# A change to a kernel

A Trainium2 kernel in raw Bass. Each change is traced through the code before it is run; then its result is given, and at the end why.

## The inputs

From the reference program:

~~~python
kernel_name = 'mk_adaln_ffn_d1_seqx_r4_c89a0a'
_drawn_inputs = setup_inputs
def setup_inputs(seed: int=0):
    np.random.seed(seed)
    _w = jnp.asarray
    def _rec_inputs():
        import jax
        import jax.numpy as jnp
        _rk = jax.random.key(seed)
        x = 7.22e-05 + 1 * jax.random.normal(jax.random.fold_in(_rk, 1), (16, 256, 512), jnp.float32)
        _lenS = 256 - jax.random.randint(jax.random.fold_in(_rk, 7), (16,), 0, max(1, 256 // 4) + 1, jnp.int32)
        _lenS2 = 256 - jax.random.randint(jax.random.fold_in(_rk, 8), (16,), 0, max(1, 256 // 4) + 1, jnp.int32)
        cond_2048 = jax.random.bernoulli(jax.random.fold_in(_rk, 11), 0.5063, (16, 512)).astype(jnp.float32)
        return (x, cond_2048)
    x, cond_2048 = _rec_inputs()
    def _L0_cond_setup():
        import jax, jax.numpy as jnp
        import numpy as np
        NH = 8
        NEG = -1e+30
        key = jax.random.key(seed)
        k1, k2, k3, k4 = jax.random.split(key, 4)
        B, D, T = (4, 256, 512)
        x = jax.random.normal(k1, (B, D, T), dtype=jnp.float32)
        mask = jax.random.randint(k2, (B, T), 0, 2).astype(jnp.float32)
        lim = float(np.sqrt(6.0 / (D + D)))
        Wq = jax.random.uniform(k3, (D, D), dtype=jnp.float32, minval=-lim, maxval=lim)
        Wo = jax.random.uniform(k4, (D, D), dtype=jnp.float32, minval=-lim, maxval=lim)
        return {'x': x, 'mask': mask, 'Wq': Wq, 'Wo': Wo}
    _L0_cond_all = _L0_cond_setup()
    _L0_cond_in = {k: v for k, v in _L0_cond_all.items() if k in ('Wq', 'Wo')}
    del _L0_cond_all
    def _L0_ffn_setup():
        import jax, jax.numpy as jnp
        import numpy as np
        B, S, D, I, E, K = (4, 256, 512, 256, 8, 2)
        key = jax.random.key(seed)
        ks = jax.random.split(key, 7)
        def w(k, shape, fan_in):
            return jax.random.normal(k, shape, dtype=jnp.float32) * fan_in ** (-0.5)
        return {'hidden_states': jax.random.normal(ks[0], (B, S, D), dtype=jnp.float32), 'router_w': w(ks[1], (D, E), D), 'gate_up_w': w(ks[2], (E, D, 2 * I), D), 'down_w': w(ks[3], (E, I, D), I), 'shared_gate_w': w(ks[4], (D, I), D), 'shared_up_w': w(ks[5], (D, I), D), 'shared_down_w': w(ks[6], (I, D), I)}
    _L0_ffn_all = _L0_ffn_setup()
    _L0_ffn_in = {k: v for k, v in _L0_ffn_all.items() if k in ('router_w', 'gate_up_w', 'down_w', 'shared_gate_w', 'shared_up_w', 'shared_down_w')}
    del _L0_ffn_all
    return {'x': x, 'cond_2048': cond_2048, 'L0_cond_Wq': _L0_cond_in['Wq'], 'L0_cond_Wo': _L0_cond_in['Wo'], 'L0_ffn_router_w': _L0_ffn_in['router_w'], 'L0_ffn_gate_up_w': _L0_ffn_in['gate_up_w'], 'L0_ffn_down_w': _L0_ffn_in['down_w'], 'L0_ffn_shared_gate_w': _L0_ffn_in['shared_gate_w'], 'L0_ffn_shared_up_w': _L0_ffn_in['shared_up_w'], 'L0_ffn_shared_down_w': _L0_ffn_in['shared_down_w']}
def setup_inputs(seed=0):
    import zlib
    import numpy as np
    out = dict(_drawn_inputs(seed))
    spreads = {}
    factors = {}
    for name, (base, spread) in spreads.items():
        noise = np.random.default_rng([zlib.crc32(name.encode()), seed]).standard_normal(out[name].shape)
        drawn = base * np.exp(spread * noise) if base else spread * noise
        out[name] = jnp.asarray(drawn.astype(out[name].dtype))
    for name, factor in factors.items():
        out[name] = (out[name] * factor).astype(out[name].dtype)
    return out
~~~

## The kernel

This version passes the check below. Parts that the changes do not touch are left out, as marked.

~~~python
from contextlib import ExitStack
import numpy as np
import concourse.bass as bass
from concourse import mybir
ALU = mybir.AluOpType
ACT = mybir.ActivationFunctionType
AX = mybir.AxisListType
F32 = mybir.dt.float32
F32R = mybir.dt.float32r
I32 = mybir.dt.int32
P = 128
BANK = 512
DK = 32
# ... lines 14 to 35 stand in the diff
    before = len(in_bank(MISC_SETUP, name))
    if kind != FIRST:
        before = before + len(in_bank(misc_list(FIRST), name)) + len(in_bank(misc_list(MIDDLE), name)) * (b - 1)
    return before + in_bank(misc_list(kind), name).index(name)
def setup_count(name):
    return in_bank(MISC_SETUP, name).index(name)
# ... lines 42 to 49 stand in the diff
    I = F2 // 2
    KD = D // P
    KT = T // P
    NQ = T // P
    G = D // P
    TOKENS = B * D
    TT = TOKENS // P
    SCALE = float(DK) ** -0.5
    assert T == BANK and KD == G == 2
    ctx = ExitStack()
    with ctx:
        def sb(name, shape, dt=F32):
            return ctx.enter_context(nc.sbuf_tensor(name, shape, dt))
        def sem(name):
            return ctx.enter_context(nc.semaphore(name))
        bank = [ctx.enter_context(nc.psum_tensor(f"bank{i}", [P, BANK], F32)) for i in range(8)]
        hidden = nc.dram_tensor("hidden_dram", [TOKENS, T], F32)
        ident = sb("ident", [P, P])
# ... lines 68 to 70 left out
        shared_loaded = sem("shared_loaded")
        attention = ExitStack()
        ctx.enter_context(attention)
        def sb(name, shape, dt=F32):
            return attention.enter_context(nc.sbuf_tensor(name, shape, dt))
        HPU = 4
# ... lines 77 to 101 stand in the diff
        row_max = [sb(f"row_max{g}", [P, NJ]) for g in range(G)]
        max_hi = sb("max_hi", [2 * NQ, P], F32R)
        max_lo = sb("max_lo", [2 * NQ, P], F32R)
        probsT = [sb(f"probsT{i}", [P, T]) for i in range(NPROB)]
# ... lines 106 to 108 left out
        ctxn = sb("ctxn", [P, G, T])
        hid = sb("hid", [P, KD, T])
        hidT = sb("hidT", [P, KD, KT, P])
        x_loaded = sem("x_loaded")
# ... lines 113 to 131 stand in the diff
        keys_written = sem("keys_written")
        probs_ready = sem("probs_ready")
        weighed = sem("weighed")
        ctx_copied = sem("ctx_copied")
        inv_ready = sem("inv_ready")
        hidden_stored = sem("hidden_stored")
        pool_waits_passed = sem("pool_waits_passed")
        sp_waits_passed = sem("sp_waits_passed")
# ... lines 140 to 145 left out
        def is_int(n, m):
            return isinstance(n, int) and n == m
        def tail(name):
            return tail_count(B, name)
        def four(m):
# ... lines 151 to 155 left out
        def _(sp):
            def load_max(b, g, two, name, count):
                i = BANK_OF[name]
                sp.wait_ge(emptied[i], count + 1)
# ... lines 160 to 162 left out
                        .then_inc(max_loaded[g], 16)
            def store_hidden(b, copied):
                for i in range(2):
                    sp.wait_ge(emptied[i], copied[i])
# ... lines 167 to 194 stand in the diff
            sp.wait_ge(hidden_stored, 16 * B + 16)
        @block.gpsimd
        def _(pool):
            nc.gpsimd.memset(ident[:, :], 0.0).then_inc(ident_cleared, 1)
# ... lines 199 to 244 stand in the diff
            def turn(dst, src, n=P):
                return nc.tensor.transpose(dst, src, ident[0:n, 0:n])
            def turn_blocks(dst, src, n):
                for k in range(n):
                    last = turn(dst[:, k * P:(k + 1) * P], src(k))
# ... lines 250 to 267 stand in the diff
            def turn_ctx(m, u, two):
                pe.wait_ge(ctx_copied, 2 * u + two + 1)
                return turn_blocks(m, lambda k: ctx_raw[two][:, k * P:(k + 1) * P], NQ)
            def turn_normed(m, name, count):
                pe.wait_ge(emptied[BANK_OF[name]], count)
                return turn_blocks(m, lambda k: ctx_nat[:, k, :, :].rearrange("p h d -> p (h d)"), NQ)
            def hidden_half(m, e, copied):
                pe.wait_ge(emptied[BANK_OF["prev_normed1"]], copied)
                for g in range(G):
                    last = nc.tensor.matmul(m[:, :], woT[:, g, e * P:(e + 1) * P], ctxn[:, g, :],
                                            start=(g == 0), stop=(g == G - 1))
                return last
            def turn_hidden(m, e, copied):
                pe.wait_ge(emptied[BANK_OF[f"prev_hid{e}"]], copied)
                return turn_blocks(m, lambda k: hid[:, e, k * P:(k + 1) * P], KT)
            def route(m, copied):
                for e in range(KD):
                    pe.wait_ge(emptied[BANK_OF[f"prev_hidT{e}"]], copied[e])
                    for k in range(KT):
                        last = nc.tensor.matmul(m[:, e * E:(e + 1) * E], hidT[:, e, k, :], router_sb[:, k, :],
                                                start=(k == 0), stop=(k == KT - 1))
                return last
            def use(name, count, f, *args):
                i = BANK_OF[name]
                if not is_int(count, 0):
                    pe.wait_ge(emptied[i], count)
                f(misc[i], *args).then_inc(written[i], 1)
            def use_misc(b, kind, slot):
                for name, s, _ in misc_list(kind):
# ... lines 297 to 300 left out
                    done = lambda n: misc_count(b, kind, n) + 1
                    job = {
                        "prev_ctx1_1": (turn_ctx, u - 1, 1), "ctx0_0": (turn_ctx, u, 0),
                        "ctx0_1": (turn_ctx, u, 1), "ctx1_0": (turn_ctx, u + 1, 0),
                        "max0_1": (turn_max, u, 0, 1), "max1_0": (turn_max, u + 1, 1, 0),
# ... lines 306 to 315 stand in the diff
                        elif "T" in name:
                            j = (turn_hidden, int(name[-1]), done(f"prev_hid{name[-1]}"))
                        else:
                            j = (hidden_half, int(name[-1]), done("prev_normed1"))
                    else:
                        j = job[name]
# ... lines 322 to 344 stand in the diff
                    pe.wait_ge(probs_ready, n - 1)
                nc.tensor.matmul(key_bank[j % 2][:, :], k_stack[g][0:K_ALL, h, k * P:(k + 1) * P],
                                 q_stack[g][0:K_ALL, h, :], start=True, stop=True).then_inc(keys_written, 1)
            def weigh(u, g, j):
                n = NJ * u + j
                two, k, h, half = head_and_block(j)
                pe.wait_ge(probs_ready, n + 1)
                if k == 0 and half == 0:
                    if not (isinstance(u, int) and 2 * u + two < 2):
                        pe.wait_ge(ctx_copied, 2 * u + two - 1)
                nc.tensor.matmul(ctx_bank[two][half * 64:half * 64 + 64, :], vals[g][:, k, h, :],
                                 probsT[j % NPROB][:, :], start=(k == 0), stop=(k == NQ - 1)).then_inc(weighed, 1)
            pe.wait_ge(ident_ready, 1)
            for i, name in enumerate(("wqT", "woT")):
                pe.wait_ge(weights_loaded[i], 16)
                last = None
                for k in range(KD):
                    for m in range(KD):
# ... lines 363 to 389 stand in the diff
                    u = 2 * b + g
# ... lines 391 to 400 stand in the diff
                    if s % GROUP_W == 1 and (kind != FIRST or s > 1):
                        for i in range(j - GROUP_W - 1, j - 1):
                            if i >= 0:
                                weigh(u, g, i)
# ... lines 405 to 416 left out
            use("tail_router", tail("tail_router"), route, [tail(f"tail_hidT{e}") + 1 for e in range(2)])
        @block.scalar
        def _(act):
            def empty(name, count, dst, view=lambda m: m[:, :]):
# ... lines 421 to 440 stand in the diff
                if not is_int(n, 0):
                    u2, g, two = max_place(n)
                    act.wait_ge(max_loaded[g], u2)
                nc.scalar.activation(max_hi[:, :], misc[i][0:2 * NQ, 0:P], ACT.Copy, scale=-1.0).then_inc(max_hi_ready, 1)
            def max_place(n):
                b, g, two = n
                return 64 * b + 32 * (two + 1), g, two
            def exp(n, j):
                act.wait_ge(keys_written, n + 1)
                if not (isinstance(n, int) and n < NPROB):
                    act.wait_ge(weighed, n - NPROB + 1)
                nc.scalar.activation(probsT[j % NPROB][:, :], key_bank[j % 2][:, :], ACT.Exp, scale=SCALE)\
                    .then_inc(probs_ready, 1)
            def copy_ctx(u, two):
                act.wait_ge(weighed, NJ * u + 2 * NQ * (two + 1))
                nc.scalar.activation(ctx_raw[two][:, :], ctx_bank[two][:, :], ACT.Copy).then_inc(ctx_copied, 1)
            def empty_misc(b, kind, slot):
                for name, s, _ in misc_list(kind):
# ... lines 459 to 468 stand in the diff
                        empty(name, c, ctxn[:, 0, :])
                    elif name == "prev_hid0":
                        act.wait_ge(hidden_stored, 16 * b)
                        empty(name, c, hid[:, 0, :])
# ... lines 473 to 477 left out
                        upper_max(name, c, (b, 0, 1))
                    elif name == "max1_1":
                        upper_max(name, c, (b, 1, 0))
                    elif name == "next_max0_0":
# ... lines 482 to 496 stand in the diff
                    g, j = divmod(s, NJ)
                    exp(NJ * (2 * b + g) + j, j)
                    if j == 1 and (kind != FIRST or g == 1):
                        copy_ctx(2 * b + g - 1, 1)
# ... lines 501 to 508 stand in the diff
            act.wait_ge(hidden_stored, 16 * B)
            empty("tail_hid0", tail("tail_hid0"), hid[:, 0, :])
            empty("tail_hidT0", tail("tail_hidT0"), hidT[:, 0, :, :], four)
        @block.vector
        def _(dve):
            def empty(name, count, dst, view=lambda m: m[:, :]):
# ... lines 515 to 520 stand in the diff
                nc.vector.tensor_reduce(row_max[g][:, c:c + 1], logit_bank[i % 2][:, :], AX.X, ALU.max)\
                    .then_inc(logits_reduced, 1)
            def lower_max(name, count, n):
                i = BANK_OF[name]
                dve.wait_ge(max_hi_ready, n + 1)
                nc.vector.scalar_tensor_tensor(out=max_lo[:, :], in0=misc[i][0:2 * NQ, 0:P], scalar=-1.0,
                                               in1=max_hi[:, :].bitcast(F32), op0=ALU.mult, op1=ALU.subtract)\
                    .then_inc(emptied[i], 1)
            def normalise(name, count, u, two):
# ... lines 530 to 532 left out
                dve.wait_ge(written[i], count + 1)
                nc.vector.reciprocal(inv_sum[two][:, :, :], v[:, :, :, DK]).then_inc(inv_ready, 1)
                dve.wait_ge(inv_ready, n + 1)
                nc.vector.tensor_tensor(ctx_nat[:, :, 2 * two:2 * two + 2, :], v[:, :, :, 0:DK],
                                        inv_sum[two][:, :, :].unsqueeze(3).broadcast_to([P, NQ, 2, DK]), ALU.mult)\
                    .then_inc(emptied[i], 1)
            def empty_misc(b, kind, slot):
                for name, s, _ in misc_list(kind):
# ... lines 541 to 548 stand in the diff
                    elif name == "prev_hidT1":
                        empty(name, c, hidT[:, 1, :, :], four)
                    elif name == "prev_router":
# ... lines 552 to 564 left out
                        normalise(name, c, 2 * b, 0)
                    elif name == "ctx0_1":
                        normalise(name, c, 2 * b, 1)
# ... lines 568 to 579 stand in the diff
            for i in range(5):
                reduce(0, 0, 1, i)
            def body(b, kind):
                for s in range(2 * NJ):
                    g, j = divmod(s, NJ)
                    u = 2 * b + g
                    du, two, i = logits_at(j)
# ... lines 587 to 591 left out
            dve.wait_ge(hidden_stored, 16 * B)
# ... lines 593 to 597 left out
        NT = -(-(2 * TOKENS + E * (P - 1)) // (2 * P)) * 2
        KI = I // P
        def sb(name, shape, dt=F32):
            return ctx.enter_context(nc.sbuf_tensor(name, shape, dt))
        gate_up_sb = sb("gate_up_sb", [P, E * KT, F2])
        down_sb = sb("down_sb", [P, E * KI, T])
        experts_loaded = sem("experts_loaded")
# ... lines 605 to 616 left out
        with routing:
# ... lines 618 to 674 left out
            def _(sp):
# ... lines 676 to 681 left out
            def _(pool):
# ... lines 683 to 698 left out
                for q in range(2 * TT // GROUP):
# ... lines 700 to 702 left out
                    for k, what in (0, token_no[:, t:t + GROUP]), (2, prob_lo[:, c, t:t + GROUP]):
                        last = nc.gpsimd.tensor_tensor(at_tile[q % 2][:, :, k, :], tile_hot[q % 2][:, :, :],
                                                       what.unsqueeze(2).broadcast_to(wide), ALU.mult)
                    last.then_inc(pool_parts_ready, 1)
            @block2.scalar
            def _(act):
                act.wait_ge(shared_loaded, 48)
                for hi, _, w in shared_parts:
                    nc.scalar.activation(hi[:, :, :], w[:, :, :], ACT.Copy).then_inc(shared_hi_ready, 1)
# ... lines 712 to 714 left out
            def _(pe):
# ... lines 716 to 720 left out
                for q in range(2 * TT // GROUP):
                    pe.wait_ge(tiles_ready, q + 1)
                    pe.wait_ge(pool_parts_ready, q + 1)
                    for k in range(GROUP):
                        n = q * GROUP + k
                        last = nc.tensor.matmul(bank[2][:, 0:3 * NT], at_place[q % 2][:, k, :],
                                                at_tile[q % 2][:, k, :, :].rearrange("p a b -> p (a b)"),
                                                start=(n == 0), stop=(n == 2 * TT - 1))
                    last.then_inc(group_added, 1)
            @block2.vector
            def _(dve):
                done = [0]
                def link(ins):
                    done[0] += 1
                    ins.then_inc(chain, 1)
                    dve.wait_ge(chain, done[0])
# ... lines 737 to 753 left out
                v.tensor_tensor(both[:, :, :], chosen[0][:, :, :], chosen[1][:, :, :], ALU.add).then_inc(both_ready, 1)
# ... lines 755 to 814 left out
        tok_loaded = [sem(f"tok_loaded{i}") for i in range(2)]
# ... lines 816 to 820 left out
        with experts:
# ... lines 822 to 862 left out
            def _(pool):
                def step(n, i):
# ... lines 865 to 869 left out
                    nc.gpsimd.tensor_copy(row_no[i][:, :], slot_token[:, bass.ds(n, 1)]).then_inc(row_no_ready, 1)
# ... lines 871 to 877 left out
            def _(dve):
# ... lines 879 to 907 left out
            def _(act):
# ... lines 909 to 934 left out
            def _(sp):
# ... lines 936 to 947 left out
            def _(pe):
# ... lines 949 to 951 left out
                def turn_in(n, i):
# ... lines 953 to 955 left out
                    for k in range(KT):
                        last = nc.tensor.transpose(inT_bank[i][:, k * P:(k + 1) * P],
                                                   rows_scaled[i][:, k * P:(k + 1) * P], ident[:, :])
                    last.then_inc(in_turned, 1)
                def gate_up(n, i, e):
# ... lines 961 to 963 left out
                    for k in range(KT):
# ... lines 965 to 967 left out
                        last = nc.tensor.matmul(gu_bank[i][:, :], rows_T[i][:, k, :], w,
                                                start=(k == 0), stop=(k == KT - 1))
                    last.then_inc(gu_done, 1)
                def turn_h(n, i):
# ... lines 972 to 974 left out
                    for k in range(KI):
                        last = nc.tensor.transpose(hT_bank[i][:, k * P:(k + 1) * P],
                                                   act_h[i][:, k * P:(k + 1) * P], ident[:, :])
                    last.then_inc(h_turned, 1)
                def down(n, i, e):
# ... lines 980 to 982 left out
                    for k in range(KI):
                        w = down_sb[:, bass.ds(e * KI + k, 1), :].rearrange("p o f -> p (o f)")
                        last = nc.tensor.matmul(out_bank[i][:, :], act_hT[i][:, k, :], w,
# ... lines 986 to 1000 left out
        with shared:
# ... lines 1002 to 1047 left out
            def _(sp):
# ... lines 1049 to 1053 left out
                def load_x(b, i):
                    if not first_rows(b):
                        sp.wait_ge(x_added, 2 * (b - 1))
                        sp.sem_inc(sp_waits_passed, 1)
                    sp.dma_start(x_in[i][:, :, :], x[bass.ds(b, 1)].rearrange("o (k p) t -> p (o k) t", p=P))\
                        .then_inc(x_in_loaded[i], 16)
# ... lines 1060 to 1227 left out
def kernel(**inputs):
# ... lines 1229 to 1233 left out
    for name in _INS:
        a = np.ascontiguousarray(inputs[name])
        arrays[f"in_{name}"] = a
        args.append(nc.dram_tensor(f"in_{name}", a.shape, mybir.dt.from_np(a.dtype), kind="ExternalInput").ap())
    shape = inputs["x"].shape
    args.append(nc.dram_tensor("out_0", shape, F32, kind="ExternalOutput").ap())
# ... lines 1240 to 1242 left out
~~~

## The check

Each version is built for the chip and then run in the instruction-level simulator with its race detector on. The run must end, and the outputs must be finite and agree with the reference within bounds. A version can fail by a data race, a semaphore race, a deadlock, NaN or inf, wrong values, a read of memory that it has not written, or a refusal by the build. The simulator fills memory that was never written with NaN and refuses most reads of bytes that still belong to an earlier tile. The race detector takes semaphore waits and drains, with what follows from them, as order. Queue order serves between TensorE's matmuls and transposes, except in the row-tile case below; on another engine it does not order a compute instruction's write after an earlier compute instruction's read, whatever the distance. It also counts as data races, when nothing orders them, two engines on one PSUM bank and 32-partition quadrant, reads included; two matmuls from different row tiles of one tiling mode into one bank and quadrant; and two Pool instructions in which different Q7 cores both read or both write the same 16 partitions, the cores being counted from each operand's start partition. A wait on an engine's compute instruction covers its earlier compute instructions. Most reads of SBUF or PSUM bytes last written under another tensor's name are refused, padding included.

## Change 1, to the kernel above

~~~diff
--- before.py
+++ after.py
@@ -14,22 +14,19 @@
 NEG = -1e30
 LOWEST = -3.0e38
 FIRST, MIDDLE, LAST = range(3)
-MISC = [("k1_0", 0, 0), ("q1_0", 1, 1), ("k1_1", 2, 0), ("max0_1", 3, 1), ("q1_1", 4, 0), ("prev_ctx1_1", 4, 1),
-        ("next_q0", 5, 0), ("prev_normed1", 6, 1), ("prev_hid0", 7, 0), ("prev_hid1", 8, 1), ("k1_2", 9, 0),
-        ("q1_2", 10, 1), ("prev_hidT0", 10, 0), ("max1_0", 11, 1), ("k1_3", 12, 0), ("ctx0_0", 12, 1),
-        ("q1_3", 13, 0), ("prev_hidT1", 14, 1),
-        ("k0_0", 16, 0), ("q0_0", 17, 1), ("k0_1", 18, 0), ("max1_1", 19, 1), ("q0_1", 20, 0), ("ctx0_1", 20, 1),
-        ("prev_router", 22, 0), ("normed0", 22, 1), ("next_q1", 23, 0), ("k0_2", 25, 1), ("q0_2", 26, 0),
-        ("next_max0_0", 27, 1), ("k0_3", 28, 0), ("ctx1_0", 28, 1), ("q0_3", 29, 0)]
-MISC_SETUP = [("wqT", 0), ("woT", 1), ("maskT", 0), ("q0", 0)] \
-    + [(f"s0{c}_{h}", i) for h in range(4) for i, c in enumerate("kq")] + [("q1", 0), ("max0", 1)]
+MISC = [("v1", 2, 0), ("max0_1", 3, 1), ("proj0", 4, 0), ("prev_ctx1_1", 5, 1), ("prev_normed1", 7, 1),
+        ("prev_hid0", 8, 0), ("prev_hid1", 9, 1), ("max1_0", 11, 0), ("ctx0_0", 12, 1), ("prev_hidT0", 13, 0),
+        ("prev_hidT1", 14, 1),
+        ("v0", 18, 0), ("max1_1", 19, 1), ("proj1", 20, 0), ("ctx0_1", 21, 1), ("normed0", 23, 1),
+        ("prev_router", 24, 0), ("next_max0_0", 27, 0), ("ctx1_0", 28, 1)]
+MISC_SETUP = [("wqT", 0), ("woT", 1), ("p0", 0), ("p1", 1), ("first_v0", 0), ("max0", 1)]
 MISC_TAIL = [("tail_ctx1", 0), ("tail_normed", 1), ("tail_hid0", 0), ("tail_hid1", 1), ("tail_hidT0", 0),
              ("tail_hidT1", 1), ("tail_router", 0)]
 BANK_OF = dict([(m[0], m[-1]) for m in MISC + MISC_SETUP + MISC_TAIL])
 def misc_list(kind):
     return [m for m in MISC
             if not (kind == FIRST and m[0].startswith("prev"))
-            and not (kind == LAST and (m[0].startswith("next") or m[0][:2] in ("k0", "q0")))]
+            and not (kind == LAST and m[0] in ("next_max0_0", "proj0", "proj1", "v0"))]
 def in_bank(uses, name):
     return [m[0] for m in uses if m[-1] == BANK_OF[name]]
 def misc_count(b, kind, name):
@@ -42,8 +39,6 @@
 def tail_count(rows, name):
     return len(in_bank(MISC_SETUP, name)) + len(in_bank(misc_list(FIRST), name)) + len(in_bank(misc_list(LAST), name)) \
         + len(in_bank(misc_list(MIDDLE), name)) * (rows - 2) + in_bank(MISC_TAIL, name).index(name)
-def fp32r(value):
-    return float((np.float32(value).view(np.uint32) & np.uint32(0xFFFFF000)).view(np.float32))
 def build(nc, x, cond, wq, wo, router_w, gate_up_w, down_w, sh_gate_w, sh_up_w, sh_down_w, out):
     B, D, T = x.shape
     E, _, F2 = gate_up_w.shape
@@ -77,25 +72,25 @@
         NJ = HPU * NQ
         NPROB = 8
         GROUP_W = 4
-        BIAS_ROWS = 5
-        MASK_ONE = 2.0 ** 50
-        MASK_NEG = fp32r(NEG / SCALE / BIAS_ROWS / MASK_ONE)
-        R_MASK, R_MAX = 3 * DK, 3 * DK + BIAS_ROWS
-        K_MAX, K_ALL = R_MAX, R_MAX + 2
+        MASK_NEG = 2.0 ** 102
+        R_MASK, R_MAX = 3 * DK, 3 * DK + 1
+        K_LOGIT, K_ALL = 3 * DK, R_MAX + 2
+        PAIR_LOADS = 16 * 2 * 6
         logit_bank, key_bank, ctx_bank, misc = bank[0:2], bank[2:4], bank[4:6], bank[6:8]
         w_nat = sb("w_nat", [P, 2, KD, D])
         wqT = sb("wqT", [P, KD, D])
         woT = sb("woT", [P, KD, D])
         router_sb = sb("router_sb", [P, KT, E])
         x_row = sb("x_row", [P, KD, T])
-        ident_r = sb("ident_r", [P, P], F32R)
-        mask_nat = sb("mask_nat", [B * NQ, P])
-        mask_cols = sb("mask_cols", [P, B * NQ])
-        mask_now = sb("mask_now", [P, NQ])
-        q_nat = sb("q_nat", [P, NQ, P])
-        qm = sb("qm", [P, NQ, P])
-        q_cols = [sb(f"q_cols{g}", [P, NQ, HPU, P], F32R) for g in range(G)]
-        k_cols = [sb(f"k_cols{g}", [P, NQ, HPU, P], F32R) for g in range(G)]
+        mask_rows = sb("mask_rows", [B, T])
+        mask_q = sb("mask_q", [B, T])
+        mask_k = sb("mask_k", [B, T])
+        mask_wide = sb("mask_wide", [P, T])
+        mask_dram = nc.dram_tensor("mask_dram", [2, B, HPU, T], F32)
+        qt = [sb(f"qt{g}", [P, T]) for g in range(G)]
+        qm = sb("qm", [P, T])
+        q_hi = [sb(f"q_hi{g}", [P, T], F32R) for g in range(G)]
+        q_lo = [sb(f"q_lo{g}", [P, T], F32R) for g in range(G)]
         q_stack = [sb(f"q_stack{g}", [P, HPU, T], F32R) for g in range(G)]
         k_stack = [sb(f"k_stack{g}", [P, HPU, T], F32R) for g in range(G)]
         vals = [sb(f"vals{g}", [P, NQ, HPU, 2 * DK]) for g in range(G)]
@@ -113,19 +108,20 @@
         weights_loaded = [sem(f"weights_loaded{i}") for i in range(2)]
         router_loaded = sem("router_loaded")
         mask_loaded = sem("mask_loaded")
+        mask_split = sem("mask_split")
+        mask_stored = sem("mask_stored")
+        wide_loaded = sem("wide_loaded")
+        stack_loaded = [[sem(f"stack_loaded{g}_{two}") for two in range(2)] for g in range(G)]
+        mask_row_loaded = [sem(f"mask_row_loaded{g}") for g in range(G)]
         max_loaded = [sem(f"max_loaded{g}") for g in range(G)]
         ident_cleared = sem("ident_cleared")
         ident_ready = sem("ident_ready")
-        ident_r_ready = sem("ident_r_ready")
         ones_ready = sem("ones_ready")
         written = [sem(f"misc_written{i}") for i in range(2)]
         emptied = [sem(f"misc_emptied{i}") for i in range(2)]
-        vals_ready = sem("vals_ready")
-        cols_cleared = sem("cols_cleared")
-        mask_copied = sem("mask_copied")
-        cols_ready = sem("cols_ready")
         qm_ready = sem("qm_ready")
         hi_ready = sem("hi_ready")
+        lo_ready = sem("lo_ready")
         logits_written = sem("logits_written")
         logits_reduced = sem("logits_reduced")
         max_hi_ready = sem("max_hi_ready")
@@ -167,28 +163,71 @@
                     sp.sem_inc(sp_waits_passed, 1)
                 sp.dma_start(hidden[bass.ds(b * D, D), :].rearrange("(k p) t -> p k t", p=P), hid[:, :, :])\
                     .then_inc(hidden_stored, 16)
+            def load_stacks(b, g, two):
+                if not is_int(b, 0):
+                    sp.wait_ge(keys_written, NJ * (2 * b - 2 + g) + 2 * NQ * (two + 1))
+                    sp.sem_inc(sp_waits_passed, 1)
+                sp.wait_ge(lo_ready, 2 * b + g + 1)
+                sp.sem_inc(sp_waits_passed, 1)
+                for h in range(2 * two, 2 * two + 2):
+                    for stack, parts in ((k_stack[g], (q_hi[g], q_hi[g], q_lo[g])),
+                                         (q_stack[g], (q_hi[g], q_lo[g], q_hi[g]))):
+                        for r, part in enumerate(parts):
+                            sp.dma_start(stack[r * DK:(r + 1) * DK, h, :].bitcast(F32),
+                                         part[h * DK:(h + 1) * DK, :].bitcast(F32))\
+                                .then_inc(stack_loaded[g][two], 16)
+            def load_mask_row(b, g):
+                for i, stack in enumerate((q_stack[g], k_stack[g])):
+                    sp.dma_start(stack[R_MASK:R_MASK + 1, :, :].bitcast(F32), mask_dram[i, bass.ds(b, 1), :, :])\
+                        .then_inc(mask_row_loaded[g], 16)
+            def load_x(b):
+                if not is_int(b, 0):
+                    name = "p1" if is_int(b, 1) else "proj1"
+                    count = setup_count("p1") if is_int(b, 1) else misc_count(b - 2, MIDDLE, "proj1")
+                    sp.wait_ge(written[BANK_OF[name]], count + 1)
+                    sp.sem_inc(sp_waits_passed, 1)
+                    sp.wait_ge(qm_ready, 2 * b)
+                    sp.sem_inc(sp_waits_passed, 1)
+                sp.dma_start(x_row[:, :, :], x[bass.ds(b, 1)].rearrange("o (k p) t -> p (o k) t", p=P))\
+                    .then_inc(x_loaded, 16)
+                sp.dma_start(mask_wide[:, :], cond[bass.ds(b, 1), :].broadcast_to([P, T])).then_inc(wide_loaded, 16)
             sp.sem_inc(hidden_stored, 16)
             sp.dma_start(w_nat[:, 0, :, :], wq.rearrange("(m p) d -> p m d", p=P)).then_inc(weights_loaded[0], 16)
-            sp.dma_start(x_row[:, :, :], x[0].rearrange("(k p) t -> p k t", p=P)).then_inc(x_loaded, 16)
-            sp.dma_start(mask_nat[:, :], cond.rearrange("b (q p) -> (b q) p", p=P)).then_inc(mask_loaded, 16)
+            load_x(0)
+            sp.dma_start(mask_rows[:, :], cond).then_inc(mask_loaded, 16)
             sp.dma_start(w_nat[:, 1, :, :], wo.rearrange("(m p) d -> p m d", p=P)).then_inc(weights_loaded[1], 16)
             sp.dma_start(router_sb[:, :, :], router_w.rearrange("(k p) e -> p k e", p=P)).then_inc(router_loaded, 16)
+            sp.wait_ge(mask_split, 2)
+            for i, part in enumerate((mask_q, mask_k)):
+                for h in range(HPU):
+                    sp.dma_start(mask_dram[i, :, h, :], part[:, :]).then_inc(mask_stored, 16)
+            load_stacks(0, 0, 0)
+            load_stacks(0, 0, 1)
+            sp.wait_ge(mask_stored, 16 * 2 * HPU)
+            sp.wait_ge(ones_ready, 2 * G)
+            load_mask_row(0, 0)
+            load_stacks(0, 1, 0)
             load_max(0, 0, 0, "max0", setup_count("max0"))
             for dst, src in zip(shared_in, (sh_gate_w, sh_up_w)):
                 sp.dma_start(dst[:, :, :], src.rearrange("(k p) i -> p k i", p=P)).then_inc(shared_loaded, 16)
             sp.dma_start(shared_out[:, :, :], sh_down_w.rearrange("(k p) d -> p k d", p=P)).then_inc(shared_loaded, 16)
             def body(b, kind):
                 if kind != LAST:
-                    sp.wait_ge(qm_ready, 2 * b + 2)
-                    sp.sem_inc(sp_waits_passed, 1)
-                    sp.dma_start(x_row[:, :, :], x[bass.ds(b + 1, 1)].rearrange("o (k p) t -> p (o k) t", p=P))\
-                        .then_inc(x_loaded, 16)
+                    load_x(b + 1)
+                load_stacks(b, 1, 1)
+                load_mask_row(b, 1)
                 load_max(b, 0, 1, "max0_1", misc_count(b, kind, "max0_1"))
+                if kind != LAST:
+                    load_stacks(b + 1, 0, 0)
                 if kind != FIRST:
                     store_hidden(b - 1, [misc_count(b, kind, f"prev_hid{i}") + 1 for i in range(2)])
                 load_max(b, 1, 0, "max1_0", misc_count(b, kind, "max1_0"))
+                if kind != LAST:
+                    load_stacks(b + 1, 0, 1)
+                    load_mask_row(b + 1, 0)
                 load_max(b, 1, 1, "max1_1", misc_count(b, kind, "max1_1"))
                 if kind != LAST:
+                    load_stacks(b + 1, 1, 0)
                     load_max(b + 1, 0, 0, "next_max0_0", misc_count(b, kind, "next_max0_0"))
             rows(sp, body)
             store_hidden(B - 1, [tail(f"tail_hid{i}") + 1 for i in range(2)])
@@ -199,46 +238,27 @@
             pool.wait_ge(ident_cleared, 1)
             nc.gpsimd.affine_select(out=ident[:, :], in_=ident[:, :], compare_op=ALU.not_equal, fill=1.0,
                                     base=0, pattern=[[-1, P]], channel_multiplier=1).then_inc(ident_ready, 1)
-            def split(b, g, name, copied):
+            pool.wait_ge(mask_loaded, 16)
+            nc.gpsimd.tensor_scalar(mask_k[:, :], mask_rows[:, :], MASK_NEG, -MASK_NEG, ALU.mult, ALU.add)\
+                .then_inc(mask_split, 1)
+            nc.gpsimd.tensor_copy(mask_q[:, :], mask_rows[:, :]).then_inc(mask_split, 1)
+            def split(b, g, name, count):
                 u = 2 * b + g
+                pool.wait_ge(emptied[BANK_OF[name]], count + 1)
+                pool.wait_ge(wide_loaded, 16 * (b + 1))
                 if not is_int(u, 0):
-                    pool.wait_ge(cols_ready, 4 * u)
-                    pool.wait_ge(hi_ready, 4 * u)
+                    pool.wait_ge(lo_ready, u)
                     pool.sem_inc(pool_waits_passed, 1)
-                nc.gpsimd.tensor_copy(mask_now[:, :], mask_cols[:, bass.ds(b * NQ, NQ)]).then_inc(mask_copied, 1)
-                pool.wait_ge(mask_copied, u + 1)
-                pool.wait_ge(emptied[BANK_OF[name]], copied)
-                nc.gpsimd.tensor_tensor(qm[:, :, :], q_nat[:, :, :],
-                                        mask_now[:, :].unsqueeze(2).broadcast_to([P, NQ, P]), ALU.mult)\
-                    .then_inc(qm_ready, 1)
-                m = mask_now[:, :].unsqueeze(2).unsqueeze(3).broadcast_to([P, NQ, HPU, BIAS_ROWS])
-                nc.gpsimd.tensor_scalar(q_cols[g][:, :, :, R_MASK:R_MAX], m, MASK_ONE, None, ALU.mult)\
-                    .then_inc(cols_ready, 1)
-                nc.gpsimd.tensor_scalar(k_cols[g][:, :, :, R_MASK:R_MAX], m, -MASK_NEG, MASK_NEG, ALU.mult, ALU.add)\
-                    .then_inc(cols_ready, 1)
-                pool.wait_ge(hi_ready, 4 * u + 1)
-                whole = qm[:, :, :].rearrange("p k (h d) -> p k h d", h=HPU)
-                for cols, at in ((q_cols[g], DK), (k_cols[g], 2 * DK)):
-                    nc.gpsimd.tensor_tensor(cols[:, :, :, at:at + DK], whole,
-                                            q_cols[g][:, :, :, 0:DK].bitcast(F32), ALU.subtract)\
-                        .then_inc(cols_ready, 1)
-            def values(u, g, steps_before):
-                if steps_before is not None:
-                    pool.wait_ge(weighed, steps_before)
-                    pool.sem_inc(pool_waits_passed, 1)
-                nc.gpsimd.tensor_copy(vals[g][:, :, :, 0:DK], q_nat[:, :, :].rearrange("p k (h d) -> p k h d", h=HPU))\
-                    .then_inc(vals_ready, 1)
-            pool.wait_ge(cols_cleared, 4)
-            pool.wait_ge(emptied[BANK_OF["maskT"]], setup_count("maskT") + 1)
-            split(0, 0, "q0", setup_count("q0") + 1)
-            values(0, 0, None)
-            split(0, 1, "q1", setup_count("q1") + 1)
+                nc.gpsimd.tensor_tensor(qm[:, :], qt[g][:, :], mask_wide[:, :], ALU.mult).then_inc(qm_ready, 1)
+                pool.wait_ge(hi_ready, u + 1)
+                nc.gpsimd.tensor_tensor(q_lo[g][:, :], qm[:, :], q_hi[g][:, :].bitcast(F32), ALU.subtract)\
+                    .then_inc(lo_ready, 1)
+            split(0, 0, "p0", setup_count("p0"))
+            split(0, 1, "p1", setup_count("p1"))
             def body(b, kind):
-                values(2 * b + 1, 1, None if kind == FIRST else 2 * NJ * b)
                 if kind != LAST:
-                    split(b + 1, 0, "next_q0", misc_count(b, kind, "next_q0") + 1)
-                    values(2 * b + 2, 0, 2 * NJ * b + NJ)
-                    split(b + 1, 1, "next_q1", misc_count(b, kind, "next_q1") + 1)
+                    for g in range(G):
+                        split(b + 1, g, f"proj{g}", misc_count(b, kind, f"proj{g}"))
             rows(pool, body)
         @block.tensor
         def _(pe):
@@ -250,18 +270,13 @@
                 return last
             def project_q(m, b, g):
                 pe.wait_ge(x_loaded, 16 * (b + 1))
-                for q in range(NQ):
-                    for k in range(KD):
-                        last = nc.tensor.matmul(m[:, q * P:(q + 1) * P], x_row[:, k, q * P:(q + 1) * P],
-                                                wqT[:, k, g * P:(g + 1) * P], start=(k == 0), stop=(k == KD - 1))
+                for k in range(KD):
+                    last = nc.tensor.matmul(m[:, :], wqT[:, k, g * P:(g + 1) * P], x_row[:, k, :],
+                                            start=(k == 0), stop=(k == KD - 1))
                 return last
-            def turn_cols(m, u, cols, h):
-                pe.wait_ge(hi_ready, 4 * u + 4)
-                pe.wait_ge(cols_ready, 4 * u + 4)
-                for k in range(NQ):
-                    last = nc.tensor.matmul(m[:, k * P:(k + 1) * P], cols[:, k, h, :], ident_r[:, :],
-                                            start=True, stop=True)
-                return last
+            def turn_values(m, g, name, count):
+                pe.wait_ge(emptied[BANK_OF[name]], count)
+                return turn_blocks(m, lambda k: qt[g][:, k * P:(k + 1) * P], NQ)
             def turn_max(m, u, g, two):
                 pe.wait_ge(logits_reduced, 4 * NQ * u + 2 * NQ * (two + 1))
                 return turn(m[0:2 * NQ, 0:P], row_max[g][:, 2 * NQ * two:2 * NQ * (two + 1)])
@@ -306,10 +321,13 @@
                         "max1_1": (turn_max, u + 1, 1, 1), "next_max0_0": (turn_max, u + 2, 0, 0),
                         "prev_normed1": (turn_normed, "prev_ctx1_1", "prev_ctx1_1"),
                         "normed0": (turn_normed, "ctx0_1", "ctx0_1"),
-                        "next_q0": (project_q, b + 1, 0), "next_q1": (project_q, b + 1, 1)}
-                    if name[1] in "01" and name[0] in "qk":
-                        h, g = int(name[-1]), int(name[1])
-                        j = (turn_cols, u + 1 if g else u + 2, (q_cols if name[0] == "q" else k_cols)[g], h)
+                        "proj0": (project_q, b + 1, 0), "proj1": (project_q, b + 1, 1)}
+                    if name == "v0":
+                        j = (turn_values, 0, "proj0", done("proj0"))
+                    elif name == "v1":
+                        before = setup_count("p1") if kind == FIRST else None
+                        j = (turn_values, 1, "p1", before + 1) if kind == FIRST \
+                            else (turn_values, 1, "proj1", last_proj1(b))
                     elif name.startswith("prev_hid") or name == "prev_router":
                         if name == "prev_router":
                             j = (route, [done("prev_hidT0"), done("prev_hidT1")])
@@ -322,23 +340,23 @@
                         if j[0] is turn_normed:
                             j = (turn_normed, j[1], done(j[2]))
                     use(name, c, *j)
+            def last_proj1(b):
+                return misc_count(b - 1, MIDDLE, "proj1") + 1 if not is_int(b, 0) else None
             def find_logits(u, g, two, i):
                 n = 4 * NQ * u + 2 * NQ * two + i
                 h, q = 2 * two + i // NQ, i % NQ
                 if not (isinstance(n, int) and n < 2):
                     pe.wait_ge(logits_reduced, n - 1)
-                nc.tensor.matmul(logit_bank[i % 2][:, :], q_stack[g][0:K_MAX, h, q * P:(q + 1) * P],
-                                 k_stack[g][0:K_MAX, h, :], start=True, stop=True).then_inc(logits_written, 1)
-            def stack_ready(name, count):
-                pe.wait_ge(emptied[BANK_OF[name]], count + 1)
+                nc.tensor.matmul(logit_bank[i % 2][:, :], q_stack[g][0:K_LOGIT, h, q * P:(q + 1) * P],
+                                 k_stack[g][0:K_LOGIT, h, :], start=True, stop=True).then_inc(logits_written, 1)
             def head_and_block(j):
                 two, k, h = j // (2 * NQ), (j // 2) % NQ, j % 2
                 return two, k, 2 * two + h, h
             def find_keys(b, g, j):
                 n = NJ * (2 * b + g) + j
                 two, k, h, _ = head_and_block(j)
-                if j == 2:
-                    pe.wait_ge(vals_ready, 2 * b + g + 1)
+                if j == 0:
+                    pe.wait_ge(mask_row_loaded[g], 32 * (b + 1))
                 if j % (2 * NQ) == 0:
                     pe.wait_ge(max_loaded[g], 64 * b + 32 * (two + 1))
                 if not (isinstance(n, int) and n < 2):
@@ -363,27 +381,19 @@
                         c = k * D + m * P
                         last = turn(misc[BANK_OF[name]][:, c:c + P], w_nat[:, i, m, k * P:(k + 1) * P])
                 last.then_inc(written[BANK_OF[name]], 1)
-            pe.wait_ge(mask_loaded, 16)
-            use("maskT", setup_count("maskT"), lambda m: turn(m[:, 0:B * NQ], mask_nat[:, :], B * NQ))
-            pe.wait_ge(emptied[BANK_OF["wqT"]], 1)
-            use("q0", setup_count("q0"), project_q, 0, 0)
-            pe.wait_ge(ident_r_ready, 1)
-            for name, _ in MISC_SETUP:
-                if name.startswith("s0"):
-                    use(name, setup_count(name), turn_cols, 0, (q_cols if name[2] == "q" else k_cols)[0], int(name[-1]))
-                if name == "q1":
-                    use(name, setup_count(name), project_q, 0, 1)
-            for name, _ in MISC_SETUP:
-                if name.startswith("s0"):
-                    stack_ready(name, setup_count(name))
+            for g in range(G):
+                pe.wait_ge(emptied[BANK_OF["wqT"]], 1)
+                use(f"p{g}", setup_count(f"p{g}"), project_q, 0, g)
+            use("first_v0", setup_count("first_v0"), turn_values, 0, "p0", setup_count("p0") + 1)
+            pe.wait_ge(ones_ready, 2 * G)
+            pe.wait_ge(stack_loaded[0][0], PAIR_LOADS)
             for i in range(2 * NQ):
                 find_logits(0, 0, 0, i)
             use("max0", setup_count("max0"), turn_max, 0, 0, 0)
+            pe.wait_ge(stack_loaded[0][1], PAIR_LOADS)
             for i in range(5):
                 find_logits(0, 0, 1, i)
             pe.wait_ge(router_loaded, 16)
-            pe.wait_ge(ones_ready, G)
-            pe.wait_ge(emptied[BANK_OF["woT"]], setup_count("woT") + 1)
             def body(b, kind):
                 for s in range(2 * NJ):
                     g, j = divmod(s, NJ)
@@ -391,10 +401,8 @@
                     last_unit = kind == LAST and g == 1
                     du, two, i = logits_at(j)
                     if not (last_unit and du):
-                        if i % NQ == 0:
-                            stacks = [f"{c}{1 - g}_{2 * two + i // NQ}" for c in "kq"]
-                            for name in {BANK_OF[m]: m for m in stacks}.values():
-                                stack_ready(name, misc_count(b, kind, name))
+                        if i == 0:
+                            pe.wait_ge(stack_loaded[g ^ du][two], PAIR_LOADS * (b + g + 1))
                         find_logits(u + du, g ^ du, two, i)
                     find_keys(b, g, j)
                     use_misc(b, kind, s)
@@ -421,20 +429,16 @@
                 i = BANK_OF[name]
                 act.wait_ge(written[i], count + 1)
                 nc.scalar.activation(dst, view(misc[i]), ACT.Copy).then_inc(emptied[i], 1)
-            def empty_q(name, count, u):
-                if not is_int(u, 0):
-                    act.wait_ge(qm_ready, u)
-                    act.wait_ge(vals_ready, u)
-                empty(name, count, q_nat[:, :, :], four)
-            def upper(u, g, parts):
-                act.wait_ge(qm_ready, u + 1)
-                whole = qm[:, :, :].rearrange("p k (h d) -> p k h d", h=HPU)
-                places = (q_cols[g], 0), (q_cols[g], 2 * DK), (k_cols[g], 0), (k_cols[g], DK)
-                for cols, at in places[parts]:
-                    nc.scalar.activation(cols[:, :, :, at:at + DK], whole, ACT.Copy)\
-                        .then_inc(hi_ready, 1)
-            def empty_stack(name, count, stack, h):
-                empty(name, count, stack[:, h, :])
+            def upper(b, g, name, count):
+                if not is_int(b, 0):
+                    act.wait_ge(qm_ready, 2 * b + g - 1)
+                empty(name, count, qt[g][:, :])
+            def split(b, g):
+                act.wait_ge(qm_ready, 2 * b + g + 1)
+                if not is_int(b, 0):
+                    for two in range(2):
+                        act.wait_ge(stack_loaded[g][two], PAIR_LOADS * b)
+                nc.scalar.activation(q_hi[g][:, :], qm[:, :], ACT.Copy).then_inc(hi_ready, 1)
             def upper_max(name, count, n):
                 i = BANK_OF[name]
                 act.wait_ge(written[i], count + 1)
@@ -459,10 +463,8 @@
                     if s != slot:
                         continue
                     c = misc_count(b, kind, name)
-                    if name in ("next_q0", "next_q1"):
-                        empty_q(name, c, 2 * b + 2 + int(name[-1]))
-                    elif name[0] == "k":
-                        empty_stack(name, c, k_stack[int(name[1])], int(name[-1]))
+                    if name in ("proj0", "proj1"):
+                        upper(b + 1, int(name[-1]), name, c)
                     elif name == "prev_normed1":
                         empty(name, c, ctxn[:, 1, :])
                     elif name == "normed0":
@@ -482,15 +484,10 @@
                         upper_max(name, c, (b, 1, 1))
             empty("wqT", 0, wqT[:, :, :], lambda m: m[:, :].rearrange("p (k c) -> p k c", k=KD))
             empty("woT", 0, woT[:, :, :], lambda m: m[:, :].rearrange("p (k c) -> p k c", k=KD))
-            nc.scalar.activation(ident_r[:, :], ident[:, :], ACT.Copy).then_inc(ident_r_ready, 1)
-            empty("maskT", setup_count("maskT"), mask_cols[:, :], lambda m: m[:, 0:B * NQ])
-            empty_q("q0", setup_count("q0"), 0)
-            upper(0, 0, slice(0, 4))
-            for name, _ in MISC_SETUP:
-                if name.startswith("s0k"):
-                    empty_stack(name, setup_count(name), k_stack[0], int(name[-1]))
-            empty_q("q1", setup_count("q1"), 1)
-            upper(1, 1, slice(0, 4))
+            upper(0, 0, "p0", setup_count("p0"))
+            upper(0, 1, "p1", setup_count("p1"))
+            for g in range(G):
+                split(0, g)
             upper_max("max0", setup_count("max0"), 0)
             def body(b, kind):
                 for s in range(2 * NJ):
@@ -501,8 +498,8 @@
                     if j == 2 * NQ + 1:
                         copy_ctx(2 * b + g, 0)
                     empty_misc(b, kind, s)
-                    if 7 <= j < 11 and kind != LAST:
-                        upper(2 * b + 2 + g, g, slice(j - 7, j - 6))
+                    if j == 6 and kind != LAST:
+                        split(b + 1, g)
             rows(act, body)
             copy_ctx(2 * B - 1, 1)
             empty("tail_normed", tail("tail_normed"), ctxn[:, 1, :])
@@ -515,6 +512,11 @@
                 i = BANK_OF[name]
                 dve.wait_ge(written[i], count + 1)
                 nc.vector.tensor_copy(dst, view(misc[i])).then_inc(emptied[i], 1)
+            def empty_values(name, count, u_before):
+                g = int(name[-1])
+                if not (isinstance(u_before, int) and u_before < 0):
+                    dve.wait_ge(weighed, NJ * (u_before + 1))
+                empty(name, count, vals[g][:, :, :, 0:DK], lambda m: m[:, :].rearrange("p (k h d) -> p k h d", k=NQ, h=HPU))
             def reduce(u, g, two, i):
                 dve.wait_ge(logits_written, 4 * NQ * u + 2 * NQ * two + i + 1)
                 c = 2 * NQ * two + i
@@ -541,8 +543,8 @@
                     if s != slot:
                         continue
                     c = misc_count(b, kind, name)
-                    if name[0] == "q":
-                        empty(name, c, q_stack[int(name[1])][:, int(name[-1]), :])
+                    if name in ("v0", "v1"):
+                        empty_values(name, c, 2 * b - 1 if name == "v1" else 2 * b)
                     elif name == "prev_hid1":
                         dve.wait_ge(hidden_stored, 16 * b)
                         empty(name, c, hid[:, 1, :])
@@ -568,12 +570,9 @@
                     elif name == "ctx1_0":
                         normalise(name, c, 2 * b + 1, 0)
             for g in range(G):
-                nc.vector.memset(k_cols[g][:, :, :, R_MAX:P].bitcast(F32), 1.0).then_inc(cols_cleared, 1)
-                nc.vector.memset(q_cols[g][:, :, :, R_MAX:P].bitcast(F32), 0.0).then_inc(cols_cleared, 1)
+                nc.vector.memset(k_stack[g][R_MASK:P, :, :].bitcast(F32), 1.0).then_inc(ones_ready, 1)
                 nc.vector.memset(vals[g][:, :, :, DK:2 * DK], 1.0).then_inc(ones_ready, 1)
-            for name, _ in MISC_SETUP:
-                if name.startswith("s0q"):
-                    empty(name, setup_count(name), q_stack[0][:, int(name[-1]), :])
+            empty_values("first_v0", setup_count("first_v0"), -1)
             for i in range(2 * NQ):
                 reduce(0, 0, 0, i)
             lower_max("max0", setup_count("max0"), 0)
~~~

### Trace

1. Hunks in order.
 - MISC tables: new jobs v0/v1, proj0/proj1, p0/p1 and first_v0; the `k`/`q` turns go; max1_0 and next_max0_0 move to misc bank 0.
 - Constants: `MASK_NEG = 2**102`, R_MASK 96, R_MAX 97, K_LOGIT 96, K_ALL 99, PAIR_LOADS 192.
 - Buffers: `q_cols`, `k_cols`, `q_nat` go; `qt`, `q_hi`, `q_lo`, `mask_*` and `mask_dram` come.
 - Semaphores: `mask_split`, `mask_stored`, `wide_loaded`, `stack_loaded`, `mask_row_loaded`, `lo_ready` come.
 - SP: `load_stacks`, `load_mask_row`, `load_x`.
 - Pool: new `split`, which makes `qm` and `q_lo`.
 - PE: `project_q` swaps its operands; `turn_values` is new; waits move to the stack loads.
 - ACT: `upper` fills `qt`, `split` fills `q_hi`. DVE: `empty_values`; memset of `k_stack` rows 96..127.

2. Arithmetic. `matmul(m, wqT[:,k,g*P..], x_row[:,k,:])` gives [128, 512], feature by token. Stacks hold k=(hi,hi,lo) and q=(hi,lo,hi): hi·hi + lo·hi + hi·lo. Row 96 is mask_q times mask_k, with mask_k = 0 or -2^102; rows 97 and 98 of `k_stack` are 1.0. Is a max taken without the mask (K_LOGIT = 96) still usable? `qm` is zero at masked keys, so their logits are 0, and a live query's own key gives a nonnegative logit, so the max is the same. A masked query has zeros in rows 0..96 and stays uniform, as with the old mask product. -2^102 times SCALE is about -9e29, finite, and exp gives 0.

3. Are rows 0..98 written before the key matmul? Rows 0..95 come from 2 heads x 2 stacks x 3 parts = 12 DMAs, 192 counts, which is PAIR_LOADS. Row 96 has two DMAs; `pe.wait_ge(mask_row_loaded[g], 32 * (b + 1))` takes both. `k_stack` rows 97 and 98 come from the memset behind `ones_ready, 2 * G`. SP's first `load_mask_row` waits for the same 4, so the memset cannot land over row 96. `mask_dram` is read after `mask_stored` 128 = 8 DMAs. The body of `load_max` is left out; its q rows follow R_MAX. Its completion wait stays in `find_keys`.

4. Can a stack be overwritten while read? `load_stacks(b,g,two)` waits for keys_written 16(2b-2+g)+8(two+1). For (1,0,0) that is 8: the keys of unit 0, half 0. Those logits are earlier PE instructions, and a wait on an engine's compute instruction covers its earlier compute instructions. `load_mask_row` always comes after `load_stacks(b,g,1)`, hence after all 16 keys of the old unit. Each next batch starts after PE passed the old counter's wait, so a partial count cannot stand in for an older batch.

5. `qt`, `qm`, `q_hi`, `q_lo`. Pool's `qm` for unit u waits for `lo_ready, u`; that lo came after `hi_ready, u`, so both readers of the old `qm` are done. ACT's `q_hi` waits for `stack_loaded` 192b on both halves, so the DMAs have read it; Pool's `q_lo` follows through `hi_ready`. ACT's `qt` write waits for qm_ready 2b+g-1, the Pool read two units back, and for `written` of proj. PE issued the older v turn before that proj (v0 at slot 18, next proj0 at 4; v1 at 2, proj1 at 20), so it is covered. All Pool operands start at partition 0, so cores match.

6. `misc_count(b - 2, MIDDLE, "proj1")` in `load_x(2)`: is it right when row 0 is FIRST? Bank 0 has 3 setup uses, 6 FIRST and 9 MIDDLE. The formula gives 3+6-9+6 = 6, so the wait is written[0] >= 7. Row 0's proj1 is the eighth use: wqT, p0, first_v0, v1, proj0, max1_0, v0, proj1. Alone this would let x_row be overwritten under proj1's matmuls.
 The next line is `sp.wait_ge(qm_ready, 2 * b)` = 4. The fourth `qm` is Pool's split(1,1), which waited for emptied[0] >= 8 from `misc_count(0, FIRST, "proj1")` = 7. That empty followed PE's eighth `written`. The chain reaches SP, so the low count is harmless. The same 4 covers `mask_wide`. For b = 3 the count is 16, plus 1, which is exact.

7. `last_proj1(1)` has the same error: 7 instead of 8. v1 is itself in bank 0, and `use` first waits for emptied[0] >= 9, which includes proj1's empty. Closed. In FIRST it waits for emptied[1] >= 2, p1's use.

8. `vals_ready` is gone: what orders `vals` before `weigh`? DVE's empty of v0 increments emptied[0], and proj1 (slot 20) waits for it before the next row's weighs. v1 is followed by proj0 (slot 4), or prev_hid0 (slot 8) in LAST; unit 2b+1 is weighed from s = 21. first_v0 is followed by v1 at slot 2, and the first weigh is at s = 5. In the other direction, v0 waits for weighed 16(2b+1) and v1 for 32b. PE issues those last weighs at s = 17 and s = 1, where i = -4..-1 falls to the left-out branch for the older unit, before the slots 18 and 2.

9. Deadlock on SP's order. Setup: `mask_split` needs only Pool's first work; lo_ready 1 and 2 need p0 and p1, which PE gives without any stack. Body b:
 - load_x(b+1) needs qm_ready 2b+2, from proj1 of the previous body (p1 for b = 0).
 - load_stacks(b,1,1) needs keys 32b; PE needs it at s = 11, since the logits run 13 ahead (8 + 5 in setup).
 - load_max(b,0,1) needs slot 3 and serves s = 8.
 - load_stacks(b+1,0,0) needs keys 32b+8 (s = 7) and lo_ready 2b+3, from proj0 at slot 4 and ACT's split at s = 6; it serves s = 19.
 - store_hidden needs slots 8 and 9. load_max(b,1,0) needs slot 11 and serves s = 16.
 - load_stacks(b+1,0,1) needs keys 32b+16 (s = 15) and serves s = 27. load_max(b,1,1) needs slot 19 and serves s = 24.
 - load_stacks(b+1,1,0) needs keys 32b+24 (s = 23) and lo_ready 2b+4 (slot 20, ACT at s = 22), and serves the next body's s = 3. next_max0_0 is at slot 27.
 Each need comes at an earlier step than the use it serves. ACT's split for row b+1 needs stack loads of row b, already issued. In LAST the next-row loads vanish with their jobs.

10. PE wait value `PAIR_LOADS * (b + g + 1)`: g = 0 leads to unit (b,1), 192(b+1); g = 1 leads to (b+1,0), 192(b+2). Both match.

11. Banks. Setup bank 0 is wqT, p0, first_v0; bank 1 is woT, p1, max0. p1's use waits for emptied[1] >= 1, which also covers `woT`. The maxes use `BANK_OF`, and `lower_max` waits for `max_hi_ready`, so ACT and DVE do not share a bank in time. turn_normed, turn_hidden and route read their counts from the bank of the right job; ctx_nat's turns (7, 23) lie between its writes (5, 12, 21, 28).

12. Legality and space. Pool touches only SBUF. The memset covers partitions 96..127. Stack DMAs are [32, 512] on both sides, mask rows [1, 4, 512]. Four 8 KiB cols buffers go, against smaller additions, so space shrinks. Every new DMA is awaited before the phase ends.

13. Weighing. The riskiest access is load_x(2) onto x_row, with its count one low; `sp.wait_ge(qm_ready, 2 * b)` closes it. No open fault remains in the printed lines; the residue is the left-out `load_max` body and helper lines. The forecast is a pass.

Verdict before the run: it passes the check (chance of passing: 84 in 100).

### Result

The version passed the check. It also gave the right result on a Trainium2 chip.

## Why change 1 passed

A near version failed with a data race:

~~~text
RaceCondition: Single-core race (core 0)
WRITE(k_stack0) without proper synchronization with prior op WRITE(k_stack0) which is DVE instruction #1, but this WRITE is only synchronized with DVE instructions through #0. The current op is SDMA packets on HWDGE queue of SP (qSPDynamicHW) engines 0 (#39 on engine 0).
Prior Instruction I-2204 : DVE Memset out=[dt.float32@k_stack0_set+196608:[[2048, 32], [1, 2048]]] mode=Const constant=1065353216  update:S[ones_ready]++1
[cut]
~~~

From that version to this one:

~~~diff
--- before.py
+++ after.py
@@ -205,4 +205,5 @@
             load_stacks(0, 0, 1)
             sp.wait_ge(mask_stored, 16 * 2 * HPU)
+            sp.wait_ge(ones_ready, 2 * G)
             load_mask_row(0, 0)
             load_stacks(0, 1, 0)
~~~

The easiest break is row 96 of `k_stack`, which two writers share. DVE's `nc.vector.memset(k_stack[g][R_MASK:P, :, :].bitcast(F32), 1.0)` fills partitions 96 to 127 to supply the 1.0 rows at 97 and 98. SP's `load_mask_row` then puts the mask bias into row 96 alone, and it must land second.

The line that keeps the order is `sp.wait_ge(ones_ready, 2 * G)`, a count of 4: one increment from each of the two `k_stack` and two `vals` memsets. It stands before `load_mask_row(0, 0)`, and SP issues `load_mask_row(0, 1)` later, so one wait covers both stacks.

The near version differs only by lacking that line. Its message names I-2204, a DVE Memset of 32 partitions from `+196608`, which is 96 x 2048, with constant 1065353216 (1.0), against an SP DMA write of `k_stack0`. The message does not name the DMA's source line. It is likely the `k_stack` half of `load_mask_row(0, 0)`, because `load_stacks` writes only rows 0 to 95. PE's own wait on `ones_ready` orders PE's reads but does not hold back SP. The message supplies the rule that the two writes need synchronization; the code shows that the wait provides it.

The trace in hindsight. The forecast was right. Step 3 decided it: it named the `ones_ready` wait before SP's first `load_mask_row` and said why the memset cannot land over row 96. The near run confirms that this wait is needed. Step 13 ranked `load_x(2)` as riskiest instead, an access no run isolates.

Step 6 is false in "For b = 3 the count is 16, plus 1": `misc_count(1, MIDDLE, "proj1")` is 3 + 6 + 0 + 6 = 15, so the wait is for 16, which is exact. Its figures for b = 2 recount correctly: a wait for 7 where proj1 is the eighth use, covered by `qm_ready` 4.

Steps 3, 8 and 9 leaned on left-out lines, the body of `load_max`, the older unit's weigh branch and `logits_at`. The pass raised no fault there.

To carry over. When a change fills a block of partitions with a constant on one engine and then overwrites one row of it by DMA, check that the DMA's issuing queue itself waits for the fill or for something that is ordered after it; a wait on the reading engine alone does not order the two writes.
